# A change to a kernel

A Trainium2 kernel in raw Bass. Each change is traced through the code before it is run; then its result is given, and at the end why.

## The inputs

From the reference program:

~~~python
kernel_name = 'mk_flamingo_gated_d2_seqx_r4_41f237'
~~~

The reference program's inputs, by name, type and shape:

~~~text
x: float32 [2, 1024, 256]
ctx_1024: float32 [2, 77, 256]
fside_BxSxS2_0: float32 [2, 1024, 77]
g_xattn: float32 [2]
g_ffn: float32 [2]
L0_xattn_w_q: float32 [256, 256]
L0_xattn_w_k: float32 [256, 256]
L0_xattn_w_v: float32 [256, 256]
L0_xattn_w_o: float32 [256, 256]
L0_ffn_w1: float32 [1024, 256]
L0_ffn_w2: float32 [256, 1024]
L1_xattn_Wq: float32 [256, 256]
L1_xattn_bq: float32 [256]
L1_xattn_Wk: float32 [256, 256]
L1_xattn_bk: float32 [256]
L1_xattn_Wv: float32 [256, 256]
L1_xattn_bv: float32 [256]
L1_xattn_Wo: float32 [256, 256]
L1_xattn_bo: float32 [256]
L1_xattn_distance_scaling: float32 []
L1_ffn_router_w: float32 [8, 256]
L1_ffn_router_b: float32 [8]
L1_ffn_w1: float32 [8, 256, 1024]
L1_ffn_b1: float32 [8, 1024]
L1_ffn_w2: float32 [8, 1024, 256]
L1_ffn_b2: float32 [8, 256]
L1_ffn_gamma: float32 [256]
L1_ffn_beta: float32 [256]
~~~

## The kernel

This version passes the check below. Parts that the changes do not touch are left out, as marked.

~~~python
import numpy as np
from contextlib import ExitStack
import concourse.bass as bass
from concourse import mybir
F32, F16 = mybir.dt.float32, mybir.dt.float16
ALU = mybir.AluOpType
ACT = mybir.ActivationFunctionType
AX = mybir.AxisListType
B, S, D, H, KEYS, HID = 2, 1024, 256, 16, 77, 1024
HD = D // H
N = B * S
NT = N // 128
UR = 256
NU = N // UR
UPB = NU // B
DK = D // 128
FK = HID // 128
HH = H // 2
TPH = 5
KR = -(-HH * KEYS // TPH)
KC = KR * TPH
VW = HD + 1
VH0 = [t * KR // KEYS for t in range(TPH)]
VHN = [min(HH, ((t + 1) * KR - 1) // KEYS + 1) - VH0[t] for t in range(TPH)]
SLOTS = max(VHN)
M0 = 128 - 2 * H
SX = 16.0
SW = 16.0
SY = SX * SW
SK = 16.0
SSC = SY * SK / HD ** -0.5
SM = 1024.0
SV = 64.0
SONE = SV / SX
SHIFT = 8.0
MAGIC = 1.5 * 2.0 ** 23
EPS = 1e-5
def build(nc, io):
    es = ExitStack()
    with es:
        def sb(name, shape, dt=F32):
            return es.enter_context(nc.sbuf_tensor(name, shape, dt))
        def sem(name):
            return es.enter_context(nc.semaphore(name))
        id32 = sb("id32", [128, 128])
        id16 = sb("id16", [128, 128], F16)
        idm = sb("idm", [128, 128], F16)
        ones32 = sb("ones32", [128, 128])
        hmask = sb("hmask", [128, HH], F16)
        selm = sb("selm", [128, 2, KC], F16)
        sel, mind = selm[0:KEYS, 0, :], selm[M0:, :, :]
        vm = sb("vm", [KR, TPH, SLOTS])
        xs = sb("xs", [128, NT, D])
# ... lines 54 to 77 left out
        NSC = 5
# ... lines 79 to 85 left out
        distT = space[0:KEYS, NT * KEYS:NT * KEYS + N]
        bN = sb("bN", [128, NT, KEYS], F16)
        bmT = sb("bmT", [128, N], F16)
        bT = [bmT[0:KEYS, :], sb("bT_lo", [KEYS, N], F16)]
        k32 = sb("k32", [128, DK, B * KEYS])
        ksp = [sb(f"ksp_{p}", [128, DK, B * KEYS], F16) for p in ("hi", "lo")]
        v32 = sb("v32", [KEYS, B, D])
        vsp = [sb(f"vsp_{p}", [KEYS, B, D + HD], F16) for p in ("hi", "lo")]
        kt = [sb(f"kt_{p}", [128, DK, B, KC], F16) for p in ("hi", "lo")]
        vo = sb("vo", [KR, B, 2, TPH, SLOTS, VW], F16)
        vlo = sb("vlo", [KR, B, 2, TPH, SLOTS, HD], F16)
        wsum = sb("wsum", [128, 2]); ws = sb("ws", [128, 2]); wrs = sb("wrs", [128, 2]); ws127 = sb("ws127", [128, 2])
        xT = [sb(f"xT_{p}", [128, DK, N], F16) for p in ("hi", "lo")]
        q = [sb(f"q_{p}", [128, 2, DK, UR], F16) for p in ("hi", "lo")]
        mx = sb("mx", [128, 2, 2, H]); m32 = sb("m32", [128, 2, H])
        mhl = sb("mhl", [128, 2, 2, 2 * H], F16)
        mT = sb("mT", [128, 2, UR], F16)
        p32 = sb("p32", [KR, 4, 2, UR])
        pp = [sb(f"pp_{p}", [128, 2 * 2 * TPH * UR], F16) for p in ("hi", "lo")]
        ph, pl = [t[0:KR, :].rearrange("p (a t r) -> p a t r", a=2, t=2 * TPH) for t in pp]
        rec = sb("rec", [128, 2, H])
        o32 = sb("o32", [128, 2, 2, D])
        oT = [sb(f"oT_{p}", [128, 2, DK, UR], F16) for p in ("hi", "lo")]
        xn = sb("xn", [128, 2, 2, D]); xnk = tw_raw[:, :, :].rearrange("p a (t d) -> p (a t) d", d=D)
        xq = sb("xq", [128, 2, 2, D], F16)
        st = sb("st", [128, 4, 2, 6]); mv = sb("mv", [128, 4, 2, 2]); lns = sb("lns", [128, 4, 6, 2])
        am = sb("am", [128, 4, 2]); dq1 = sb("dq1", [128, NT])
        h32, hq1 = [space[:, i * 2 * HID:(i + 1) * 2 * HID].rearrange("p (j n) -> p j n", j=2) for i in (0, 1)]
        hq = wspace[:, 0].rearrange("p a b c -> p (a b c)").bitcast(F16).rearrange("p (a j n) -> p a j n", a=2, j=2)
        ham = sb("ham", [128, 4, 2]); dq2 = sb("dq2", [128, NT])
        hqT = wspace[:, 1].rearrange("p a b c -> p (a b c)").bitcast(F16).rearrange("p (a j c r) -> p a j c r", a=2, j=2, c=FK)
        eh32 = h32[:, :, :].rearrange("p a (b c r) -> p (a b) c r", b=2, c=2)
        ehT = [t[:, 0:2 * FK * UR].rearrange("p (a c r) -> p a c r", a=2, c=FK) for t in pp]
        y32, xgb = [hq1[:, i, :].rearrange("p (a j d) -> p a j d", a=2, j=2) for i in (0, 1)]
        def psum(name, banks):
            return es.enter_context(nc.psum_tensor(name, [128, banks, 512], F32))
        psD2, psBE, psR, psS = psum("psD", 2), psum("psBE", 2), psum("psR", 2), psum("psS", 2)
        psD = [psD2[:, i, :] for i in range(2)]
        psQ, psG = psR[:, 0, :], psS[:, 0, :]
        psT = [psS[:, 1, :], psR[:, 1, :]]
        def hps(n):
            return (psD2, psR)[n % 2][:, :, :].rearrange("p b c -> p (b c)")
        def hTps(j):
            return psBE[:, j, :][:, :].bitcast(F16)[:, 0:FK * 128].rearrange("p (c r) -> p c r", c=FK)
        def eps_(n):
            return (psD2[:, 0, :], psD2[:, 1, :], psQ, psT[1])[n % 4]
        d_x = [sem(f"d_x{u}") for u in range(NU)]
        d_ctx = sem("d_ctx"); d_row = sem("d_row"); d_col = sem("d_col")
        d_w = {k: sem(f"d_w{k[1]}{k[0]}") for k in wraw}
        d_tw1 = sem("d_tw1"); d_tw2 = sem("d_tw2"); d_ew1 = sem("d_ew1"); d_ew2 = sem("d_ew2")
        d_dist = sem("d_dist")
        d_out = [sem(f"d_out{i}") for i in (0, 1)]
        s_const = sem("s_const")
        s_gate = sem("s_gate"); s_gsc = sem("s_gsc")
        s_abs = sem("s_abs"); s_wsp = sem("s_wsp"); s_ws = sem("s_ws"); s_tw = sem("s_tw"); s_tr = sem("s_tr")
        s_spl = sem("s_spl")
        s_sph = sem("s_sph")
        s_kp = sem("s_kp"); s_ks = sem("s_ks"); s_k32 = sem("s_k32"); s_v32 = sem("s_v32"); s_vp = sem("s_vp"); s_v = sem("s_v")
        s_vop = sem("s_vop"); s_vo = sem("s_vo"); s_kt = sem("s_kt"); s_ktl = sem("s_ktl")
        s_ln = sem("s_ln"); s_bt = sem("s_bt"); s_bm = sem("s_bm"); s_bias = sem("s_bias")
        c_dve = sem("c_dve"); c_pool = sem("c_pool")
        n_dve, n_pool = [0], [0]
        s_var = sem("s_var"); s_rs = sem("s_rs")
        class Stage:
            def __init__(self, tag, names):
                self.s = {n: sem(f"{n}_{tag}") for n in names.split()}
            def __getitem__(self, n):
                return self.s[n]
        A = [Stage(f"a{l}", "pq pm pmT psc ppv poT pwo pxT qhi qlo mx ms mTc exp phi plo norm oTh oTl res app xn q1 xTh xTl")
             for l in (0, 1)]
        F = Stage("f0", "pm1 phT pm2 pxT gelu amax q1 hq hTc res xn xb xTh xTl")
        E = Stage("f1", "pm1 pm2 relu hlo y xgb xb out")
        L0 = Stage("l0", "xn pxT xTh xTl")
        C_ONES, C_ID, C_HMASK, C_SEL, C_VM, C_MIND, C_ID16, C_IDM = range(1, 9)
        def ge(eng, s, n):
            if n > 0:
                eng.wait_ge(s, n)
        def parts(tile, u):
            return [t[:, :, u * UR:(u + 1) * UR] for t in tile]
        block = es.enter_context(nc.Block())
        @block.sync
        def _(sp):
            sp.dma_start(xs[:, 0:2, :], io["x"][0:UR, :].rearrange("(t p) d -> p t d", p=128)).then_inc(d_x[0], 16)
            sp.dma_start(xs[:, 2:4, :], io["x"][UR:2 * UR, :].rearrange("(t p) d -> p t d", p=128)).then_inc(d_x[1], 16)
            sp.dma_start(ctxT[:, :, :], io["ctxT"].rearrange("(c p) k -> p c k", p=128)).then_inc(d_ctx, 16)
            for l in (0, 1):
                for w in "kvqo":
                    sp.dma_start(wraw[l, w][:, :, :], io[f"w{w}{l}"].rearrange("(c p) n -> p c n", p=128)).then_inc(d_w[l, w], 16)
                if l == 0:
                    for u in range(2, NU):
                        sp.dma_start(xs[:, 2 * u:2 * u + 2, :],
                                     io["x"][u * UR:(u + 1) * UR, :].rearrange("(t p) d -> p t d", p=128)).then_inc(d_x[u], 16)
                    sp.dma_start(distN[:, :, :], io["distN"].rearrange("(t p) k -> p t k", p=128)).then_inc(d_dist, 16)
                    sp.dma_start(distT[:, :], io["distT"]).then_inc(d_dist, 16)
                    sp.dma_start(tw1_raw[:, :, :], io["tw1"].rearrange("(c p) n -> p c n", p=128)).then_inc(d_tw1, 16)
                    sp.dma_start(tw2_raw[:, :, :], io["tw2"].rearrange("(c p) n -> p c n", p=128)).then_inc(d_tw2, 16)
            sp.wait_ge(F["hq"], 2 * NU)
            sp.wait_ge(F["amax"], NU)
            sp.dma_start(ew1_raw[:, :, :], io["ew1"][0].rearrange("(c p) n -> p c n", p=128)).then_inc(d_ew1, 16)
            sp.dma_start(ew2_raw[:, :, :], io["ew2"][0].rearrange("(c p) n -> p c n", p=128)).then_inc(d_ew2, 16)
            for u in range(NU):
                sp.wait_ge(E["out"], u + 1)
                sp.dma_start(io["out"][u * UR:(u + 1) * UR, :].rearrange("(t p) d -> p t d", p=128),
                             y32[:, u % 2, :, :]).then_inc(d_out[u % 2], 16)
            for i in (0, 1):
                sp.wait_ge(d_out[i], 16 * NU // 2)
        @block.gpsimd
        def _(pool):
            def link(i):
                n_pool[0] += 1
                i.then_inc(c_pool, 1)
                pool.wait_ge(c_pool, n_pool[0])
            def diag(t, v):
                link(nc.gpsimd.memset(t[:, :], 0.0))
                nc.gpsimd.affine_select(out=t[:, :], in_=t[:, :], compare_op=ALU.not_equal, fill=v, base=0,
                                        pattern=[[-1, 128]], channel_multiplier=1).then_inc(s_const, 1)
            def keys_low(l):
                pool.wait_ge(s_ks, l + 1)
                for c in range(DK):
                    for b in range(B):
                        i = nc.gpsimd.tensor_tensor(
                            kt[1][:, c, b, 0:HH * KEYS].rearrange("p (h k) -> p h k", h=HH),
                            ksp[1][:, c:c + 1, b * KEYS:(b + 1) * KEYS].to_broadcast([128, HH, KEYS]),
                            hmask[:, :].unsqueeze(2).to_broadcast([128, HH, KEYS]), ALU.mult)
                i.then_inc(s_ktl, 1)
            def rsqrt(n):
                pool.wait_ge(s_var, n + 1)
                nc.gpsimd.tensor_tensor(lns[:, n % 4, 1, :], lns[:, n % 4, 0, :], mhalf[:, :], ALU.pow).then_inc(s_rs, 1)
            def normalise(n, out, u, scale):
                rsqrt(n)
                g = lns[:, n % 4, :, :]
                pool.wait_ge(s_rs, n + 1)
                link(nc.gpsimd.tensor_tensor(g[:, 2, :], g[:, 1, :], g[:, 1, :], ALU.mult))
                link(nc.gpsimd.tensor_tensor(g[:, 3, :], g[:, 0, :], g[:, 2, :], ALU.mult))
                link(nc.gpsimd.tensor_scalar(g[:, 4, :], g[:, 3, :], -0.5 * scale, 1.5 * scale, ALU.mult, ALU.add))
                link(nc.gpsimd.tensor_tensor(g[:, 5, :], g[:, 4, :], g[:, 1, :], ALU.mult))
                link(nc.gpsimd.tensor_tensor(out, xs[:, 2 * u:2 * u + 2, :],
                                             mv[:, n % 4, :, 0:1].to_broadcast([128, 2, D]), ALU.subtract))
                return nc.gpsimd.tensor_tensor(out, out, g[:, 5, :].unsqueeze(2).to_broadcast([128, 2, D]), ALU.mult)
            nc.gpsimd.memset(epsc[:, 1:2], 1e-9)
            nc.gpsimd.memset(epsc[:, 3:4], MAGIC)
            link(nc.gpsimd.memset(mhalf[:, :], -0.5))
            nc.gpsimd.memset(ones32[:, :], 1.0).then_inc(s_const, 1)
            diag(id32, 1.0)
            link(nc.gpsimd.memset(hmask[:, :], 1.0))
            link(nc.gpsimd.affine_select(out=hmask[:, :], in_=hmask[:, :], compare_op=ALU.is_ge, fill=0.0, base=0,
                                         pattern=[[-HD, HH]], channel_multiplier=1))
            nc.gpsimd.affine_select(out=hmask[:, :], in_=hmask[:, :], compare_op=ALU.is_ge, fill=0.0, base=HD - 1,
                                    pattern=[[HD, HH]], channel_multiplier=-1).then_inc(s_const, 1)
            rsqrt(0)
            link(nc.gpsimd.memset(selm[:, :, :], 0.0))
            selv = sel[:, 0:HH * KEYS].rearrange("p (h k) -> p h k", h=HH)
            link(nc.gpsimd.affine_select(out=selv, in_=selv, compare_op=ALU.not_equal, fill=SM, base=0,
                                         pattern=[[0, HH], [-1, KEYS]], channel_multiplier=1))
            rsqrt(1)
            for p in (0, 1):
                nc.gpsimd.memset(kt[p][:, :, :, HH * KEYS:KC], 0.0)
            nc.gpsimd.memset(vsp[0][:, :, D:D + HD], 0.0)
            nc.gpsimd.memset(vsp[1][:, :, D:D + HD], 0.0).then_inc(s_const, 1)
            link(nc.gpsimd.memset(vm[:, :, :], 1.0 / SM))
            for t in range(TPH):
                v = vm[:, t, :]
                at = KR * t - KEYS * VH0[t]
                link(nc.gpsimd.affine_select(out=v, in_=v, compare_op=ALU.is_ge, fill=0.0, base=at,
                                             pattern=[[-KEYS, SLOTS]], channel_multiplier=1))
                i = nc.gpsimd.affine_select(out=v, in_=v, compare_op=ALU.is_ge, fill=0.0, base=KEYS - 1 - at,
                                            pattern=[[KEYS, SLOTS]], channel_multiplier=-1)
                if t < TPH - 1:
                    link(i)
            i.then_inc(s_const, 1)
            for u in (2, 3):
                pool.wait_ge(L0["pxT"], u - 1)
                normalise(u, xn[:, u % 2, :, :], u, SX).then_inc(L0["xn"], 1)
            keys_low(0)
            selv = selm[0:KEYS, 1, 0:HH * KEYS].rearrange("p (h k) -> p h k", h=HH)
            link(nc.gpsimd.affine_select(out=selv, in_=selv, compare_op=ALU.not_equal, fill=SM, base=0,
                                         pattern=[[0, HH], [-1, KEYS]], channel_multiplier=1))
            for hf in (0, 1):
                v = selm[:, hf, 0:HH * KEYS].rearrange("p (h k) -> p h k", h=HH)
                for part in (0, 1):
                    i = nc.gpsimd.affine_select(out=v, in_=v, compare_op=ALU.not_equal, fill=-SM,
                                                base=-(M0 + HH * hf + H * part), pattern=[[-1, HH], [0, KEYS]],
                                                channel_multiplier=1)
                    if (hf, part) != (1, 1):
                        link(i)
            i.then_inc(s_const, 1)
            diag(id16, 1.0)
            diag(idm, SM)
            def plo_unit(l, u):
                a = A[l]
                for r in range(5):
                    n = 5 * u + r
                    pool.wait_ge(a["phi"], n + 1)
                    ge(pool, a["ppv"], 2 * (u - 1))
                    nc.gpsimd.tensor_tensor(pl[:, u % 2, 2 * r:2 * r + 2, :], p32[:, n % 4, :, :],
                                            ph[:, u % 2, 2 * r:2 * r + 2, :], ALU.subtract).then_inc(a["plo"], 1)
            for s in range(NU + 3):
                if 1 <= s < 3:
                    for u in (2 * s + 2, 2 * s + 3):
                        pool.wait_ge(L0["pxT"], u - 1)
                        normalise(u, xn[:, u % 2, :, :], u, SX).then_inc(L0["xn"], 1)
                if 0 <= s - 1 < NU:
                    plo_unit(0, s - 1)
                u = s - 3
                if 0 <= u < NU:
                    if u == 0:
                        pool.wait_ge(L0["pxT"], NU)
                    ge(pool, A[0]["xn"], 2 * u - 2)
                    normalise(NU + u, xn[:, u % 2, :, :], u, 1.0).then_inc(A[0]["app"], 1)
            pool.wait_ge(s_gsc, 3)
            for u in range(NU):
                if u == 0:
                    pool.wait_ge(A[0]["xn"], 2 * NU)
                if u == 3:
                    pool.wait_ge(A[0]["psc"], 5 * NU)
                    keys_low(1)
                ge(pool, F["pxT"], u - 1)
                normalise(2 * NU + u, xn[:, u % 2, :, :], u, SX).then_inc(F["xn"], 1)
                nc.gpsimd.tensor_tensor(xs[:, 2 * u:2 * u + 2, :], xs[:, 2 * u:2 * u + 2, :],
                                        orow[:, 0:1, :].to_broadcast([128, 2, D]), ALU.add).then_inc(F["xb"], 1)
            pool.wait_ge(s_tw, 8)
            for s in range(NU + 3):
                if 0 <= s - 1 < NU:
                    plo_unit(1, s - 1)
                u = s - 3
                if 0 <= u < NU:
                    normalise(3 * NU + u, xnk[:, 2 * u:2 * u + 2, :], u, SX).then_inc(A[1]["xn"], 1)
            for u in range(NU):
                pool.wait_ge(A[1]["res"], u + 1)
                ge(pool, E["out"], u - 1)
                for j in (0, 1):
                    i = nc.gpsimd.tensor_tensor(xgb[:, u % 2, j, :], xs[:, 2 * u + j, :], gb[:, :], ALU.add)
                i.then_inc(E["xgb"], 1)
                pool.wait_ge(A[1]["pxT"], u + 1)
                nc.gpsimd.tensor_tensor(xnk[:, 2 * u:2 * u + 2, :], xnk[:, 2 * u:2 * u + 2, :],
                                        orow[:, 1:2, :].to_broadcast([128, 2, D]), ALU.add).then_inc(E["xb"], 1)
                rsqrt(4 * NU + u)
        @block.scalar
        def _(act):
            a_ = nc.scalar.activation
            for o, name in ((bc[:, 0:2], "g_xattn"), (bc[:, 2:4], "g_ffn"), (bc[:, 4:5], "dscale"),
                            (bc[:, NSC:NSC + D], "gamma"), (bc[:, NSC + D:], "beta"), (orow[:, 0, :], "bo"), (orow[:, 1, :], "b2")):
                act.dma_start(o, io[name].to_broadcast([128, o.shape[1]])).then_inc(d_row, 16)
            act.dma_start(bq_c[:, :], io["bq"]).then_inc(d_col, 16)
            act.dma_start(bk_c[:, :], io["bk"]).then_inc(d_col, 16)
            act.dma_start(b1_c[:, :], io["b1"]).then_inc(d_col, 16)
            act.dma_start(bv_r[:, :], io["bv"]).then_inc(d_col, 16)
            def tables_kv(l):
                act.wait_ge(s_kp, l + 1)
                ge(act, s_ks, l)
                for c in range(DK):
                    src = psQ[:, c * 256:c * 256 + B * KEYS]
                    if l == 0:
                        i = a_(k32[:, c, :], src, ACT.Copy, scale=SK)
                    else:
                        i = a_(k32[:, c, :], src, ACT.Identity, scale=SK, bias=bks[:, c:c + 1])
                i.then_inc(s_k32, 1)
                act.wait_ge(s_vp, l + 1)
                ge(act, s_v, l)
                a_(v32[:, :, :], psT[1][0:KEYS, :].rearrange("p (b d) -> p b d", b=B), ACT.Copy, scale=SV).then_inc(s_v32, 1)
            def xT_hi(stage, u, bank=psT[1]):
                act.wait_ge(stage["pxT"], u + 1)
                a_(xT[0][:, :, u * UR:(u + 1) * UR], bank[:, :].rearrange("p (c r) -> p c r", c=DK),
                   ACT.Copy).then_inc(stage["xTh"], 1)
            act.wait_ge(s_const, C_ONES)
            a_(epsc[:, 0:1], epsc[:, 1:2], ACT.Copy)
            tables_kv(0)
            for u in (0, 1):
                w = "qo"[u]
                act.wait_ge(d_w[0, w], 16)
                a_(whl[0, w][0][:, :, :], wraw[0, w][:, :, :], ACT.Copy, scale=SW).then_inc(s_sph, 1)
                xT_hi(L0, u, psT[u])
            act.wait_ge(d_row, 16 * 7)
            a_(gate[:, :], bc[:, 0:4], ACT.Tanh).then_inc(s_gate, 1)
            def setup(s, r):
                if s < 3 and r == (2 if s == 0 else 4):
                    xT_hi(L0, 2 * s + 2, psT[0])
                if s == 0 and r in (0, 2):
                    act.wait_ge(d_dist, 32)
                    t, b_ = ((distN, epsc[:, 1:2]), (distT, epsc[0:KEYS, 1:2]))[r // 2]
                    a_(t, t, ACT.Ln, bias=b_).then_inc(s_ln, 1)
                if s == 1 and r in (1, 3):
                    k = r // 3
                    raw, w, d = ((tw1_raw, tw1, d_tw1), (tw2_raw, tw2, d_tw2))[k]
                    act.wait_ge(d, 16)
                    a_(w[:, :, :], raw[:, :, :], ACT.Abs, accum_out=wsum[:, k:k + 1]).then_inc(s_abs, 1)
                if s in (3, 4) and r in (1, 2, 4, 5):
                    i = {1: 0, 2: 1, 4: 2, 5: 3}[r]
                    if s == 3 and i == 0:
                        act.wait_ge(s_ws, 1)
                        act.wait_ge(s_const, C_IDM)
                    k = s - 3
                    raw = tw_raw[:, k, i * 512:(i + 1) * 512]
                    a_(raw, raw, ACT.Identity, scale=wrs[:, k:k + 1], bias=epsc[:, 3:4]).then_inc(s_tr, 1)
                t = slice(r // 3 * NT // 2, (r // 3 + 1) * NT // 2)
                c = slice(r // 3 * N // 2, (r // 3 + 1) * N // 2)
                if s == 5 and r in (1, 4):
                    act.wait_ge(s_ln, 2)
                    act.wait_ge(s_gsc, 3)
                    a_(bN[:, t, :], distN[:, t, :], ACT.Copy, scale=dcol[:, 0:1])
                if s == 6 and r in (1, 4):
                    act.wait_ge(s_bm, 1)
                    a_(bT[0][:, c], distT[:, c], ACT.Copy, scale=dcol[0:KEYS, 0:1]).then_inc(s_bt, 1)
                if s in (4, 5) and r == 3:
                    w = "qo"[s - 4]
                    act.wait_ge(d_w[1, w], 16)
                    a_(whl[1, w][0][:, :, :], wraw[1, w][:, :, :], ACT.Copy, scale=SW).then_inc(s_sph, 1)
            def expert_weights(s, r):
                raw, w, d = ((ew1_raw, ew1, d_ew1), (ew2_raw, ew2, d_ew2))[s - 2]
                if r == 1:
                    act.wait_ge(d, 16)
                n = w[0].shape[1] // 2
                i = r // 3
                a_(w[0][:, i * n:(i + 1) * n, :], raw[:, i * n:(i + 1) * n, :], ACT.Copy, scale=SW).then_inc(s_sph, 1)
            def attn_slot(l, s):
                a = A[l]
                u = s - 1
                if 0 <= u < NU:
                    act.wait_ge(a["pmT"], u + 1)
                    ge(act, a["psc"], 5 * (u - 1))
                    o = mT[M0:, u % 2, :] if l == 0 else bmT[M0:, u * UR:(u + 1) * UR]
                    a_(o, psT[1][0:2 * H, 0:UR // 2].bitcast(F16), ACT.Copy).then_inc(a["mTc"], 1)
                u = s
                if u < NU:
                    act.wait_ge(a["pq"], u + 1)
                    ge(act, a["psc"], 5 * (u - 1))
                    for c in range(DK):
                        if l == 0:
                            i = a_(q[0][:, u % 2, c, :], psQ[:, c * UR:(c + 1) * UR], ACT.Copy)
                        else:
                            i = a_(q[0][:, u % 2, c, :], psQ[:, c * UR:(c + 1) * UR], ACT.Identity, bias=bqs[:, c:c + 1])
                    i.then_inc(a["qhi"], 1)
                for r in range(6):
                    if l == 0:
                        setup(s, r)
                    if l == 1 and s in (2, 3) and r in (1, 4):
                        expert_weights(s, r)
                    u = s - 3
                    if r == 2 and 0 <= u < NU:
                        act.wait_ge(a["poT"], u + 1)
                        ge(act, a["pwo"], u - 1)
                        a_(oT[0][:, u % 2, :, :], psT[0][:, :].rearrange("p (c r) -> p c r", c=DK),
                           ACT.Copy).then_inc(a["oTh"], 1)
                    u = s - 1
                    n = 5 * u + r
                    if r < 5 and 0 <= u < NU:
                        act.wait_ge(a["psc"], n + 1)
                        ge(act, a["plo"], n - 3)
                        a_(p32[:, n % 4, :, :], psD[n % 2][0:KR, :].rearrange("p (t r) -> p t r", t=2),
                           ACT.Exp, scale=1.0 / SSC).then_inc(a["exp"], 1)
                    if r > 0 and 0 <= u < NU:
                        n -= 1
                        act.wait_ge(a["exp"], n + 1)
                        ge(act, a["ppv"], 2 * (u - 1))
                        a_(ph[:, u % 2, 2 * r - 2:2 * r, :], p32[:, n % 4, :, :], ACT.Copy).then_inc(a["phi"], 1)
                    if r == 2 and l == 0 and s > NU:
                        ternary_first(s - NU - 1)
                    if r in (0, 2) and l == 1 and NU < s < NU + 3:
                        expert_hidden(s - NU - 1, (r, r + 1))
                    u = s - 5
                    if r == 1 and l == 0 and 0 <= u < NU:
                        act.wait_ge(a["xn"], 2 * u + 1)
                        for j in (0, 1):
                            i = a_(xn[:, u % 2, j, :], xn[:, u % 2, j, :], ACT.Identity, scale=am[:, 2, j:j + 1],
                                   bias=epsc[:, 3:4])
                        i.then_inc(a["q1"], 1)
                u = s - 5
                if 0 <= u < NU:
                    if l == 0:
                        act.wait_ge(a["pxT"], u + 1)
                        a_(xT[0][:, :, u * UR:(u + 1) * UR],
                           psT[0][:, 0:256].bitcast(F16).rearrange("p (c r) -> p c r", c=DK),
                           ACT.Copy).then_inc(a["xTh"], 1)
                    else:
                        xT_hi(a, u, psT[0])
            def ternary_first(s):
                f = F
                if s == 0:
                    act.wait_ge(s_bias, 2)
                u = s
                if u < NU:
                    for j in (0, 1):
                        n = 2 * u + j
                        act.wait_ge(f["pm1"], n + 1)
                        if u > 0:
                            act.wait_ge(f["amax"], u)
                            act.wait_ge(f["q1"], 2 * u)
                        a_(h32[:, j, :], hps(n), ACT.Gelu, scale=dq1[:, n:n + 1]).then_inc(f["gelu"], 1)
                u = s - 1
                if 0 <= u < NU:
                    for j in (0, 1):
                        act.wait_ge(f["phT"], 2 * u + j + 1)
                        ge(act, f["pm2"], u - 1)
                        a_(hqT[:, u % 2, j, :, :], hTps(j), ACT.Copy).then_inc(f["hTc"], 1)
            def ternary_second(s):
                f = F
                u = s
                if u < NU:
                    for j in (0, 1):
                        n = 2 * u + j
                        act.wait_ge(f["amax"], u + 1)
                        ge(act, f["hq"], n - 1)
                        a_(hq1[:, j, :], h32[:, j, :], ACT.Identity, scale=ham[:, 2, j:j + 1], bias=epsc[:, 3:4]).then_inc(f["q1"], 1)
                u = s - 4
                if 0 <= u < NU:
                    xT_hi(f, u, psT[0])
            def ternary_slot(s):
                ternary_first(s)
                ternary_second(s)
            def expert_hidden(u, steps=range(4)):
                e = E
                if u == 0:
                    act.wait_ge(s_spl, 8)
                for r in steps:
                    n = 4 * u + r
                    act.wait_ge(e["pm1"], n + 1)
                    ge(act, e["hlo"], n - 3)
                    for i2 in (0, 1):
                        c = 2 * r + i2
                        i = a_(eh32[:, n % 4, i2, :], eps_(n)[:, i2 * UR:(i2 + 1) * UR], ACT.Relu,
                               scale=1.0 / SW, bias=b1s[:, c:c + 1])
                    i.then_inc(e["relu"], 1)
            for s in range(NU + 1):
                attn_slot(0, s)
                if s < 3:
                    xT_hi(L0, 2 * s + 3, psT[0])
                if s == NU:
                    tables_kv(1)
            for s in range(4):
                attn_slot(0, NU + 1 + s)
                ternary_second(s)
            for s in range(4, NU + 1):
                ternary_slot(s)
            attn_slot(1, 0)
            ternary_slot(NU + 1)
            attn_slot(1, 1)
            ternary_slot(NU + 2)
            attn_slot(1, 2)
            ternary_slot(NU + 3)
            for s in range(3, NU + 1):
                attn_slot(1, s)
            attn_slot(1, NU + 1)
            attn_slot(1, NU + 2)
            attn_slot(1, NU + 3)
            expert_hidden(2)
            attn_slot(1, NU + 4)
            for u in range(3, NU):
                expert_hidden(u)
        @block.vector
        def _(dve):
            v = nc.vector
            def link(i):
                n_dve[0] += 1
                i.then_inc(c_dve, 1)
                dve.wait_ge(c_dve, n_dve[0])
            def stats(n, src, eps=EPS):
                for j in (0, 1):
                    i = v.bn_stats(st[:, n % 4, j, :], src[:, j, :])
                link(i)
                for j in (0, 1):
                    i = v.bn_aggr(mv[:, n % 4, j, :], st[:, n % 4, j, :])
                link(i)
                v.tensor_scalar(lns[:, n % 4, 0, :], mv[:, n % 4, :, 1], eps, None, ALU.add).then_inc(s_var, 1)
            def refine(n, scale):
                g = lns[:, n % 4, :, :]
                dve.wait_ge(s_rs, n + 1)
                link(v.tensor_tensor(g[:, 2, :], g[:, 1, :], g[:, 1, :], ALU.mult))
                link(v.tensor_tensor(g[:, 3, :], g[:, 0, :], g[:, 2, :], ALU.mult))
                link(v.tensor_scalar(g[:, 4, :], g[:, 3, :], -0.5 * scale, 1.5 * scale, ALU.mult, ALU.add))
                link(v.tensor_tensor(g[:, 5, :], g[:, 4, :], g[:, 1, :], ALU.mult))
                return g[:, 5, :]
            def apply(n, out, src, r):
                for j in (0, 1):
                    i = v.tensor_scalar(out[:, j, :], src[:, j, :], mv[:, n % 4, j, 0:1], r[:, j:j + 1],
                                        ALU.subtract, ALU.mult)
                return i
            def xT_lo(stage, u, bank=psT[1]):
                dve.wait_ge(stage["xTh"], u + 1)
                v.tensor_tensor(xT[1][:, :, u * UR:(u + 1) * UR], bank[:, :].rearrange("p (c r) -> p c r", c=DK),
                                xT[0][:, :, u * UR:(u + 1) * UR], ALU.subtract).then_inc(stage["xTl"], 1)
            def split_keys(l):
                dve.wait_ge(s_k32, l + 1)
                ge(dve, s_ktl, l)
                link(v.tensor_copy(ksp[0][:, :, :], k32[:, :, :]))
                v.tensor_tensor(ksp[1][:, :, :], k32[:, :, :], ksp[0][:, :, :], ALU.subtract).then_inc(s_ks, 1)
            def keys_high(l, i):
                c, b = divmod(i, B)
                if l == 1 and i == 0:
                    dve.wait_ge(A[0]["psc"], 5 * NU)
                v.tensor_tensor(kt[0][:, c, b, 0:HH * KEYS].rearrange("p (h k) -> p h k", h=HH),
                                ksp[0][:, c:c + 1, b * KEYS:(b + 1) * KEYS].to_broadcast([128, HH, KEYS]),
                                hmask[:, :].unsqueeze(2).to_broadcast([128, HH, KEYS]), ALU.mult).then_inc(s_kt, 1)
            def tables_v(l, step):
                if step == 0:
# ... lines 580 to 590 left out
                i.then_inc(s_vo, 1)
                v.tensor_scalar(vo[:, b, hf, :, :, HD], vm[:, :, :], SM * SONE, None, ALU.mult).then_inc(s_vo, 1)
            def ln0_stats(u):
                dve.wait_ge(d_x[u], 16)
                stats(u, xs[:, 2 * u:2 * u + 2, :])
            def ln0_apply(u, r):
                ge(dve, L0["pxT"], u - 1)
                apply(u, xn[:, u % 2, :, :], xs[:, 2 * u:2 * u + 2, :], r).then_inc(L0["xn"], 1)
            def split_low(k, raw, hl):
                dve.wait_ge(s_sph, k)
                v.scalar_tensor_tensor(hl[1][:, :, :], raw[:, :, :], SW, hl[0][:, :, :],
                                       ALU.mult, ALU.subtract).then_inc(s_spl, 1)
            v.memset(bmT[64:128, :], 0.0).then_inc(s_bm, 1)
            ln0_stats(0)
            ln0_stats(1)
            ln0_apply(0, refine(0, SX))
            ln0_apply(1, refine(1, SX))
            ln0_stats(2)
            dve.wait_ge(s_const, C_HMASK)
            split_keys(0)
            xT_lo(L0, 0, psT[0])
            split_low(1, wraw[0, "q"], whl[0, "q"])
            ln0_stats(3)
            for i in range(4):
                keys_high(0, i)
            xT_lo(L0, 1, psT[1])
            def ln0_steps(s, r):
                u = 2 * s + 2 + r // 3
                if r % 3 == 2 and u + 2 < NU:
                    ln0_stats(u + 2)
                if r == (3 if s == 0 else 5):
                    xT_lo(L0, 2 * s + 2, psT[0])
            def small_columns(r):
                if r == 0:
# ... lines 625 to 629 left out
                    v.tensor_scalar(bks[:, :], bk_c[:, :], SK, None, ALU.mult)
                    v.tensor_scalar(b1s[:, :], b1_c[:, :], SX, None, ALU.mult)
                    link(v.tensor_scalar(dcol[:, :], bc[:, 4:5], -1.0, None, ALU.mult))
                    link(v.tensor_tensor(dcol[:, :], dcol[:, :], bc[:, 4:5], ALU.max))
                    v.tensor_scalar(dcol[:, :], dcol[:, :], -SX, None, ALU.mult).then_inc(s_gsc, 1)
                if r == 2:
                    v.tensor_scalar(gg[:, :], bc[:, NSC:NSC + D], gate[:, 3:4], None, ALU.mult)
                    v.tensor_scalar(gb[:, :], bc[:, NSC + D:], gate[:, 3:4], None, ALU.mult).then_inc(s_gsc, 1)
                if r == 5:
                    v.tensor_scalar(orow[:, 0, :], orow[:, 0, :], gate[:, 1:2], None, ALU.mult)
                    v.tensor_scalar(orow[:, 1, :], orow[:, 1, :], SX, None, ALU.mult).then_inc(s_gsc, 1)
            def ternary_scales():
                dve.wait_ge(s_wsp, 1)
                link(v.tensor_scalar(ws[:, :], psG[:, 0:2], 1.0 / (D * HID), EPS, ALU.mult, ALU.max))
                v.tensor_scalar(ws127[:, :], ws[:, :], 1.0 / 127.0, None, ALU.mult)
                v.reciprocal(wrs[:, :], ws[:, :]).then_inc(s_ws, 1)
            def ternary_round(k, i):
                raw, w = [t[:, :, :].rearrange("p c n -> p (c n)")[:, i * 512:(i + 1) * 512]
                          for t in ((tw1_raw, tw1), (tw2_raw, tw2))[k]]
                dve.wait_ge(s_tr, 4 * k + i + 1)
                link(v.tensor_scalar(raw, raw, MAGIC, 1.0, ALU.subtract, ALU.min))
                v.tensor_scalar(w, raw, -1.0, None, ALU.max).then_inc(s_tw, 1)
            def bias_low(i):
                c = slice(i * N // 2, (i + 1) * N // 2)
                dve.wait_ge(s_bt, i + 1)
                v.scalar_tensor_tensor(bT[1][:, c], distT[:, c], dcol[0:KEYS, 0:1], bT[0][:, c], ALU.mult,
                                       ALU.subtract).then_inc(s_bias, 1)
            def expert_weights_low(k, i):
                raw, w = ((ew1_raw, ew1), (ew2_raw, ew2))[k]
                c = slice(i * w[0].shape[1] // 2, (i + 1) * w[0].shape[1] // 2)
                dve.wait_ge(s_sph, 4 + 2 * k + i + 1)
                v.scalar_tensor_tensor(w[1][:, c, :], raw[:, c, :], SW, w[0][:, c, :], ALU.mult,
                                       ALU.subtract).then_inc(s_spl, 1)
            def quantise(l, u, step):
                a = A[l]
                if step == 0:
                    dve.wait_ge(a["app"], u + 1)
                    link(v.tensor_reduce(am[:, 0, :], xn[:, u % 2, :, :], AX.X, ALU.max, apply_absolute_value=True))
                    link(v.tensor_scalar(am[:, 1, :], am[:, 0, :], EPS, None, ALU.max))
                    link(v.reciprocal(am[:, 3, :], am[:, 1, :]))
                    ge(dve, a["q1"], u)
                    v.tensor_scalar(dq1[:, 2 * u:2 * u + 2], am[:, 1, :], ws127[:, 0:1], None, ALU.mult)
                    v.tensor_scalar(am[:, 2, :], am[:, 3, :], 127.0, None, ALU.mult).then_inc(a["xn"], 1)
                else:
                    dve.wait_ge(a["q1"], u + 1)
                    ge(dve, a["pxT"], u - 1)
                    v.tensor_scalar(xq[:, u % 2, :, :], xn[:, u % 2, :, :], MAGIC, None, ALU.subtract).then_inc(a["xn"], 1)
            def later_stages(l, s):
                if l == 0 and 4 <= s < 8:
                    for i in (0, 1):
                        ternary_round(*divmod(2 * (s - 4) + i, 4))
                if l == 0 and s in (5, 6):
                    split_low(s - 2, wraw[1, "qo"[s - 5]], whl[1, "qo"[s - 5]])
                if l == 0 and s in (6, 7):
                    bias_low(s - 6)
                if l == 1 and 3 <= s < 7:
                    expert_weights_low(*divmod(s - 3, 2))
            def attn_slot(l, s, ln):
# ... lines 688 to 698 left out
                for r in range(6):
# ... lines 700 to 724 left out
                    if s == 1 and 1 <= r < 5:
                        if l == 0 and r == 1:
                            dve.wait_ge(s_const, C_VM)
                        tables_v(l, r)
                u = s
                if u < NU:
                    dve.wait_ge(a["mx"], 6 * u + 6)
                    ge(dve, a["pmT"], u - 1)
                    link(v.tensor_scalar(m32[:, :, :], mx[:, u % 2, :, :], 1.0 / SM, -SHIFT * SSC / SM, ALU.mult, ALU.add))
                    link(v.tensor_copy(mhl[:, u % 2, :, 0:H], m32[:, :, :]))
                    v.tensor_tensor(mhl[:, u % 2, :, H:2 * H], m32[:, :, :], mhl[:, u % 2, :, 0:H], ALU.subtract).then_inc(a["ms"], 1)
# ... lines 736 to 798 left out
            def ternary_slot(s):
                ternary_first(s)
                ternary_second(s)
            def expert_hidden(u, steps=range(4)):
                e = E
                dve.wait_ge(A[1]["ppv"], min(2 * (NU - 1 + u), 2 * NU))
                for r in steps:
                    n = 4 * u + r
                    dve.wait_ge(e["relu"], n + 1)
                    ge(dve, e["pm2"], u - 1)
                    link(v.tensor_copy(ehT[0][:, u % 2, 2 * r:2 * r + 2, :], eh32[:, n % 4, :, :]))
                    v.tensor_tensor(ehT[1][:, u % 2, 2 * r:2 * r + 2, :], eh32[:, n % 4, :, :],
                                    ehT[0][:, u % 2, 2 * r:2 * r + 2, :], ALU.subtract).then_inc(e["hlo"], 1)
            def expert_out(u):
# ... lines 813 to 817 left out
                ge(dve, d_out[u % 2], 16 * (u // 2))
                v.scalar_tensor_tensor(y, xnk[:, 2 * u:2 * u + 2, :], SY / SX, psG[:, :].rearrange("p (j d) -> p j d", j=2),
                                       ALU.mult, ALU.add).then_inc(e["y"], 1)
                dve.wait_ge(e["y"], u + 1)
# ... lines 822 to 827 left out
            for s in range(NU + 1):
                attn_slot(0, s, NU)
                if s < 3:
                    xT_lo(L0, 2 * s + 3, psT[0])
                if s == 0:
                    split_low(2, wraw[0, "o"], whl[0, "o"])
# ... lines 834 to 871 left out
        def _(pe):
            mm, tr = nc.tensor.matmul, nc.tensor.transpose
            def x_transposes(src, done, bank=psT[1]):
                for j in (0, 1):
                    for c in range(DK):
                        i = tr(bank[:, c * UR + j * 128:c * UR + j * 128 + 128], src[:, j, c * 128:(c + 1) * 128], id32[:, :])
                i.then_inc(done, 1)
# ... lines 879 to 900 left out
            def tables_vo(l, k):
# ... lines 902 to 908 left out
                for p in (0, 1):
                    for t in range(TPH):
                        h0 = hf * HH + VH0[t]
                        i = mm(psG[0:KR, p * 240 + t * 48:p * 240 + t * 48 + 48], sel[:, t * KR:(t + 1) * KR],
                               vsp[p][:, b, h0 * HD:(h0 + SLOTS) * HD], start=(p == 0 and t == 0), stop=(p == 1 and t == TPH - 1))
                i.then_inc(s_vop, 1)
            def ln0_transposes(u):
                pe.wait_ge(L0["xn"], u + 1)
                if u == 1:
                    pe.wait_ge(s_v32, 1)
                if u > 1:
                    pe.wait_ge(L0["xTh"], u)
                    pe.wait_ge(L0["xTl"], u)
                x_transposes(xn[:, u % 2, :, :], L0["pxT"], psT[1] if u == 1 else psT[0])
            tables_kv(0)
            pe.wait_ge(s_const, C_ID)
            ln0_transposes(0)
            ln0_transposes(1)
            def scores(l, u, r):
# ... lines 928 to 938 left out
                for k in (0, 1):
# ... lines 940 to 944 left out
                    else:
                        mm(o, selm[:, hf, c], bmT[:, u * UR:(u + 1) * UR], start=(k == 0), stop=False)
                        mm(o, sel[:, c], bT[1][:, u * UR:(u + 1) * UR], start=False, stop=False)
                    mm(o, kt[0][:, hf, b, c], q[0][:, u % 2, hf, :], start=False, stop=False)
# ... lines 949 to 951 left out
            def maxima(l, u, r):
# ... lines 953 to 964 left out
                if l == 1:
                    mm(psBE[:, n % 2, 0:hn * KEYS], idm[:, :],
                       bN[:, 2 * u + j:2 * u + j + 1, :].to_broadcast([128, hn, KEYS]), start=True, stop=False)
                    first = False
# ... lines 969 to 973 left out
            def values(l, u):
# ... lines 975 to 980 left out
                for j in (0, 1):
                    rows_ = slice(j * 128, (j + 1) * 128)
                    for hf in (0, 1):
                        for t in range(TPH):
                            h0, hn = hf * HH + VH0[t], VHN[t]
                            o = psBE[:, j, h0 * VW:(h0 + hn) * VW]
                            ov = o.rearrange("p (s c) -> p s c", c=VW)
# ... lines 988 to 1010 left out
            def queries(l, u):
                a = A[l]
                ge(pe, a["qhi"], u)
                ge(pe, a["qlo"], u)
                xh, xl = parts(xT, u)
                w = whl[l, "q"]
                for c in range(DK):
                    for k in range(DK):
                        for x_, w_ in ((xh, 0), (xl, 0), (xh, 1)):
                            i = mm(psQ[:, c * UR:(c + 1) * UR], w[w_][:, k, c * 128:(c + 1) * 128], x_[:, k, :],
                                   start=(c == 0 and k == 0 and x_ is xh and w_ == 0), stop=(c == k == DK - 1 and w_ == 1))
                i.then_inc(a["pq"], 1)
            def input_transposed(l, u):
# ... lines 1024 to 1027 left out
                ge(pe, a["oTl"], min(s - 2, NU))
                pe.wait_ge(a["xn"], (2 if l == 0 else 1) * (u + 1))
                ge(pe, a["xTh"], u)
                if l == 1:
                    ge(pe, a["xTl"], u)
                if l == 0:
                    for j in (0, 1):
                        for c in range(DK):
                            i = tr(psT[0][:, (c * UR + j * 128) // 2:(c * UR + j * 128) // 2 + 64].bitcast(F16),
                                   xq[:, u % 2, j, c * 128:(c + 1) * 128], id16[:, :])
                    i.then_inc(a["pxT"], 1)
                else:
                    x_transposes(xnk[:, 2 * u:2 * u + 2, :], a["pxT"], psT[0])
            def outputs_transposed(l, u):
                a = A[l]
                if not 0 <= u < NU:
                    return
                if u == 0:
                    pe.wait_ge((L0, F)[l]["xTl"], NU)
                pe.wait_ge(a["norm"], 2 * u + 2)
                ge(pe, a["xTh"], u - 2)
# ... lines 1049 to 1057 left out
            def attn_slot(l, s):
                a = A[l]
                u = s - 1
                if 0 <= u < NU:
                    pe.wait_ge(a["ms"], u + 1)
                    ge(pe, a["mTc"], u)
                    if l == 0 and u == 0:
                        pe.wait_ge(s_const, C_ID16)
                        pe.wait_ge(L0["xTl"], 2)
                    for j in (0, 1):
                        i = tr(psT[1][0:2 * H, j * 64:(j + 1) * 64].bitcast(F16), mhl[:, u % 2, j, :], id16[:, :])
# ... lines 1069 to 1097 left out
            def before(l, u):
                pe.wait_ge((L0, F)[l]["xTl"], u + 1)
                if u == 0:
                    pe.wait_ge(s_spl, (1, 4)[l])
                    if l == 0:
                        pe.wait_ge(s_k32, 1)
                    if l == 1:
                        pe.wait_ge(s_const, C_IDM)
                        pe.wait_ge(s_bias, 2)
                        pe.wait_ge(F["hTc"], 2 * NU)
# ... lines 1108 to 1144 left out
            def ternary_second(s):
# ... lines 1146 to 1156 left out
                if 0 <= u < NU:
                    pe.wait_ge(f["xn"], u + 1)
                    if u == 0:
                        pe.wait_ge(A[0]["xTh"], NU)
                    ge(pe, f["xTh"], u)
                    ge(pe, f["xTl"], u)
                    x_transposes(xn[:, u % 2, :, :], f["pxT"], psT[0])
            def ternary_slot(s):
                ternary_first(s)
                ternary_second(s)
# ... lines 1167 to 1231 left out
_OUT = ((B, S, D), "float32")
def kernel(**inputs):
# ... lines 1234 to 1254 left out
    io = {k: nc.dram_tensor(f"in_{k}", v.shape, mybir.dt.from_np(v.dtype), kind="ExternalInput").ap()
          for k, v in arrays.items()}
    io["out"] = nc.dram_tensor("out_0", (N, D), F32, kind="ExternalOutput").ap()
# ... lines 1258 to 1261 left out
~~~

## The check

Each version is built for the chip and then run in the instruction-level simulator with its race detector on. The run must end, and the outputs must be finite and agree with the reference within bounds. A version can fail by a data race, a semaphore race, a deadlock, NaN or inf, wrong values, a read of memory that it has not written, or a refusal by the build. The simulator fills memory that was never written with NaN and refuses most reads of bytes that still belong to an earlier tile.

## Change 1, to the kernel above

~~~diff
--- before.py
+++ after.py
@@ -253,13 +253,8 @@
                 if t < TPH - 1:
                     link(i)
             i.then_inc(s_const, 1)
-            for u in (2, 3):
-                pool.wait_ge(L0["pxT"], u - 1)
-                normalise(u, xn[:, u % 2, :, :], u, SX).then_inc(L0["xn"], 1)
-            keys_low(0)
-            selv = selm[0:KEYS, 1, 0:HH * KEYS].rearrange("p (h k) -> p h k", h=HH)
-            link(nc.gpsimd.affine_select(out=selv, in_=selv, compare_op=ALU.not_equal, fill=SM, base=0,
-                                         pattern=[[0, HH], [-1, KEYS]], channel_multiplier=1))
+            pool.wait_ge(L0["pxT"], 1)
+            normalise(2, xn[:, 0, :, :], 2, SX).then_inc(L0["xn"], 1)
             for hf in (0, 1):
                 v = selm[:, hf, 0:HH * KEYS].rearrange("p (h k) -> p h k", h=HH)
                 for part in (0, 1):
@@ -270,7 +265,9 @@
                         link(i)
             i.then_inc(s_const, 1)
             diag(id16, 1.0)
-            diag(idm, SM)
+            pool.wait_ge(L0["pxT"], 2)
+            normalise(3, xn[:, 1, :, :], 3, SX).then_inc(L0["xn"], 1)
+            keys_low(0)
             def plo_unit(l, u):
                 a = A[l]
                 for r in range(5):
@@ -286,6 +283,11 @@
                         normalise(u, xn[:, u % 2, :, :], u, SX).then_inc(L0["xn"], 1)
                 if 0 <= s - 1 < NU:
                     plo_unit(0, s - 1)
+                if s == 3:
+                    selv = selm[0:KEYS, 1, 0:HH * KEYS].rearrange("p (h k) -> p h k", h=HH)
+                    link(nc.gpsimd.affine_select(out=selv, in_=selv, compare_op=ALU.not_equal, fill=SM, base=0,
+                                                 pattern=[[0, HH], [-1, KEYS]], channel_multiplier=1))
+                    diag(idm, SM)
                 u = s - 3
                 if 0 <= u < NU:
                     if u == 0:
~~~

### Trace

1. The diff, hunk by hunk.
 - Hunk 1 (gpsimd prologue): the two-trip loop over u = 2, 3 becomes a single normalise of unit 2 into xn slot 0 behind `L0["pxT"]` >= 1. `keys_low(0)` and the select that writes `selm[0:KEYS, 1, ...]` leave this place.
 - Hunk 2: after `diag(id16, 1.0)`, `diag(idm, SM)` is removed. In its place come the normalise of unit 3 into xn slot 1 behind `L0["pxT"]` >= 2, then `keys_low(0)`.
 - Hunk 3: in the loop over s, after `plo_unit(0, s - 1)`, trip s == 3 gains the `selm` slot-1 select and `diag(idm, SM)`.
 - Touched: xn, lns, mv, kt[1], selm, id16, idm; semaphores L0["xn"], s_ktl, s_rs, c_pool, s_const.

2. Hunk 1, normalise of unit 2. The wait was `L0["pxT"]` >= u - 1 = 1, and it is still 1. `rsqrt(2)` waits `s_var` >= 3, which vector supplies in `ln0_stats(2)`, issued after `ln0_apply(1, refine(1, SX))`. Those refinements need `s_rs` 1 and 2, raised by `rsqrt(0)` and `rsqrt(1)` earlier in the gpsimd prologue. Nothing here depends on the moved work.

3. Hunk 1, the fill of `mind`. The four selects run over all 128 partitions of `selm[:, hf, ...]` and fill -SM at partitions M0 + 8*hf + 16*part + h, M0 = 128 - 32 = 96. Elsewhere they keep their input. For hf = 1 that input used to hold SM in partitions 0 to 76; it now holds the zeros of `link(nc.gpsimd.memset(selm[:, :, :], 0.0))`. Partitions 96 to 127 get the same values either way, and the rows are initialised.

4. Hunk 2, unit 3 and `keys_low(0)`. The second normalise still waits for `pxT` >= 2, so slot 1 of xn is free. `keys_low` waits `s_ks` >= 1 from `split_keys(0)`, which vector reaches after `C_HMASK` = 3, already incremented. The increments so far are ones32 (1), id32 (2), hmask (3), the vsp memset (4), vm (5), mind (6), id16 (7). The numbering for `C_ID16` = 7 still holds; id16 even arrives before `keys_low`.

5. Hunk 3, the count of `s_const`. `C_IDM` = 8 now comes from `diag(idm, SM)` inside trip s == 3. The printed gpsimd program has no other eighth increment, and the constants `range(1, 9)` number exactly these eight. Who waits for 8? The tensor engine in `before(1, 0)`: `pe.wait_ge(s_const, C_IDM)`. The scalar engine waits too, in `setup`: `if s == 3 and i == 0:` then `act.wait_ge(s_ws, 1)` and `act.wait_ge(s_const, C_IDM)`.

6. Does the tensor engine still find `selm` slot 1 filled for layer 1? The moved select is followed by a link, then by the idm memset and select whose increment makes 8, and `before(1, 0)` waits for 8. That cover is adequate for layer 1. Layer 0 scores are partly left out, so which rows they read is not fully visible; `mind` starts at partition 96, away from the 0 to 76 written late.

7. Does the scalar wait come at a moment when gpsimd can already have given 8? In `setup`, i = {1: 0, 2: 1, 4: 2, 5: 3}[r], so i = 0 is r = 1 of slot s = 3. `attn_slot(0, 3)` calls `setup(s, r)` at the head of each r trip, before that trip's Exp and Copy. So the wait for 8 stands at s = 3, r = 1.

8. How many `phi` increments has scalar made by then? The phi Copy runs for r > 0 with u = s - 1.
 - Slot s = 0: u = -1, none.
 - Slot s = 1: u = 0, r = 1..5, n - 1 = 0..4, phi reaches 5.
 - Slot s = 2: u = 1, phi reaches 10.
 - Slot s = 3, r = 0: n = 10, Exp only, exp reaches 11; phi stays at 10.
 - Slot s = 3, r = 1: `setup` first, waiting for `s_const` >= 8. The phi Copy for n = 10 comes later in the same trip.

9. What must gpsimd pass before idm? Its loop, by trip:
 - s = 0: no work of these kinds.
 - s = 1: normalise units 4 and 5, `plo_unit(0, 0)` with phi waits 1..5.
 - s = 2: units 6 and 7, `plo_unit(0, 1)` with waits 6..10.
 - s = 3: `plo_unit(0, 2)` first: n = 5*2 + 0 = 10, `pool.wait_ge(a["phi"], n + 1)` is phi >= 11; later ones go up to 15. Only then come the select and `diag(idm, SM)`.

10. The two meet. Scalar at s = 3, r = 1 has phi at 10 and waits for `s_const` 8. Gpsimd at s = 3 has `s_const` at 7 and waits for phi 11. Could another engine raise phi? `a["phi"]` is incremented on the scalar Copy into `ph`, after the blocked wait in that engine's order. Could another engine raise `s_const`? Every initialisation it counts is in gpsimd's fully printed program. Before the change, `diag(idm, SM)` stood ahead of the loop, so 8 existed before any phi wait.

11. Does anything stop the run earlier? Layer 0 slots 0 to 2 need C_VM, C_ID16, kt[1], xn and plo. Those come in an order with no visible cycle: `keys_low(0)` waits only on `s_ks`, and the normalises of units 4 to 7 wait on pxT 3 to 6, fed by earlier work. The tensor and vector code for these slots is partly left out, but both blocked waits are printed and hold on any schedule. If scalar stalled first at `s_ws`, the cycle behind it would remain.

12. Weighing. The buffer moves, the `selm` rows and the numbering of the increments hold up. The certain fault is the cycle between scalar's `act.wait_ge(s_const, C_IDM)` and gpsimd's phi >= 11 in `plo_unit(0, 2)`, independent of timing. The forecast is a deadlock in layer 0, slot 3, before any output is written.

Verdict before the run: it deadlocks (chance of passing: 2 in 100).

### Result

The version deadlocked.

~~~text
DeadlockException: Deadlock detected!
simulate(): machine quiescent with 45 timeline(s) still parked — deadlock:
  core 0 I-1041: parked on SemWait { wait: SyncWait { sync_type: semaphore, id: 126, ant_name: Some("s_const"), wait_mode: sem_ge_imm, wait_value: Some(8), wait_reg: None }, receive_overhead_ns: 8 }
  core 0 I-2197: parked on SemWait { wait: SyncWait { sync_type: semaphore, id: 171, ant_name: Some("oTh_a0"), wait_mode: sem_ge_imm, wait_value: Some(1), wait_reg: None }, receive_overhead_ns: 7 }
  core 0 I-283: parked on SemWait { wait: SyncWait { sync_type: semaphore, id: 168, ant_name: Some("phi_a0"), wait_mode: sem_ge_imm, wait_value: Some(11), wait_reg: None }, receive_overhead_ns: 8 }
  core 0 I-4075: parked on SemWait { wait: SyncWait { sync_type: semaphore, id: 167, ant_name: Some("exp_a0"), wait_mode: sem_ge_imm, wait_value: Some(12), wait_reg: None }, receive_overhead_ns: 29 }
[cut]
~~~

## Trying a fix

Step 10 found this cycle: I-1041 is parked on s_const 8 and I-283 on phi_a0 11. The cut message shows both waits. A repair must raise 8 before `plo_unit(0, 2)`; moving the block just above that call keeps both fills in trip 3.

~~~diff
--- before.py
+++ after.py
@@ -282,6 +282,4 @@
                         pool.wait_ge(L0["pxT"], u - 1)
                         normalise(u, xn[:, u % 2, :, :], u, SX).then_inc(L0["xn"], 1)
-                if 0 <= s - 1 < NU:
-                    plo_unit(0, s - 1)
                 if s == 3:
                     selv = selm[0:KEYS, 1, 0:HH * KEYS].rearrange("p (h k) -> p h k", h=HH)
@@ -289,4 +287,6 @@
                                                  pattern=[[0, HH], [-1, KEYS]], channel_multiplier=1))
                     diag(idm, SM)
+                if 0 <= s - 1 < NU:
+                    plo_unit(0, s - 1)
                 u = s - 3
                 if 0 <= u < NU:
~~~

Before the moved block gpsimd now waits for phi 10 at most, which scalar reaches in slot 2, so 8 can arrive. The `s_const` order is unchanged. The late select reads what the last unlinked `mind` select wrote to `selm`; gpsimd's own links in between, the first on the memset of `diag(id16, 1.0)`, order the two. Layer 0 reads of `mind` start at partition 96, apart from the written rows. A pass is likely. Chance of passing: 87 in 100.

The patched version passed the check.

The run confirms that the cycle is gone and that no second fault that the check can see hid behind it; it was not run on a chip. Raising 8 before `plo_unit(0, 2)` was not the only way to break this cycle, as the try's "must" says: moving scalar's wait behind the `phi` increments up to 15 would break it too (not run). The patch cures the fault with no added wait. It gives up one part of the change: the `selm` select and `diag(idm, SM)` now come ahead of `plo_unit(0, 2)` instead of after it.

## Why change 1 failed

The rule comes from the code and the message: a wait must not precede, on its own engine, the increment that its producer needs. The starting kernel had the same scalar wait, and `diag(idm, SM)` ahead of the loop protected it. On a chip this would hang too (not run), since the Trainium skill's hang-debugging page names unsatisfiable semaphore waits as a cause.

The trace in hindsight. The forecast of the trace was right, and steps 8 to 10 decided it. Step 11 left open whether scalar might stall first at `s_ws`; the message parks it one line later, so that wait was met. Step 11 also rested partly on left-out tensor and vector lines for slots 0 to 2; Pool's parked wait shows that it had passed its `phi` waits up to 10, so those slots had supplied them. Step 6 left unseen which `selm` rows layer 0 reads; the patched version still fills rows 0 to 76 of slot 1 in trip 3 and passes, which settles it for the simulator only.

To carry over. When work that raises a counted semaphore is moved behind further waits, in a loop or not, list every engine that waits for that count and check that none of them waits before it gives an increment that those further waits need, directly or through another engine.
